# A change to a kernel

A Trainium2 kernel in Tile for eight cores. Each change is traced through the code before it is run; then its result is given, and at the end why.

## The inputs

From the reference program:

~~~python
kernel_name = 'mk_adaln_d1_jaxref_r8_807a4a'
~~~

The reference program's inputs, by name, type and shape, before any split over the cores:

~~~text
L0_attn_x: bfloat16 [16, 256, 128]
L0_attn_W_Q: bfloat16 [128, 128]
L0_attn_W_K: bfloat16 [128, 128]
L0_attn_W_V: bfloat16 [128, 128]
L0_attn_W_O: bfloat16 [128, 128]
L0_ffn_ln_w: bfloat16 [128]
L0_ffn_Wg: bfloat16 [128, 8]
L0_ffn_bg: bfloat16 [8]
L0_ffn_W1a: bfloat16 [8, 128, 512]
L0_ffn_b1a: bfloat16 [8, 512]
L0_ffn_W1b: bfloat16 [8, 128, 512]
L0_ffn_b1b: bfloat16 [8, 512]
L0_ffn_W2: bfloat16 [8, 512, 128]
L0_ffn_b2: bfloat16 [8, 128]
L0_c: bfloat16 [16, 128]
L0_wmod: bfloat16 [128, 768]
~~~

## The kernel

This version passes the check below.

~~~python
from contextlib import ExitStack
import numpy as np
import ml_dtypes
import concourse.bass as bass
import concourse.tile as tile
from concourse import mybir
F32, BF, F16 = mybir.dt.float32, mybir.dt.bfloat16, mybir.dt.float16
A = mybir.AluOpType
AX = mybir.AxisListType
AF = mybir.ActivationFunctionType
def input_shard_spec():
    eight = ("core_a", "core_b", "hbm")
    return {"L0_attn_x": (eight, None, None), "L0_c": (eight, None)}
def _tables():
    theta = 1.0 / 10000.0 ** (np.arange(0, 8, 2, dtype=np.float32) / 8)
    ang = np.outer(np.arange(256, dtype=np.float32), theta)
    ang = np.concatenate([ang, ang], -1)
    cos, sin = np.cos(ang).T, np.sin(ang).T
    tq = np.concatenate([cos, sin, cos, sin], 0)
    tk = np.concatenate([cos, cos, sin, sin], 0)
    return np.stack([np.tile(tq, (4, 1)), np.tile(tk, (4, 1))], 1).astype(np.float16)
def _selections():
    ident = np.eye(128, dtype=np.float32)
    flip = np.zeros((8, 8), np.float32)
    for i in range(4):
        flip[i + 4, i] = -1.0
        flip[i, i + 4] = 1.0
    plain = np.eye(8, dtype=np.float32)
    sel = np.zeros((2, 128, 512), np.float32)
    for h in range(16):
        g, j = divmod(h, 4)
        c0 = g * 128 + j * 32
        for side, parts in enumerate(((plain, flip, plain, flip), (plain, plain, flip, flip))):
            for k, part in enumerate(parts):
                sel[side, 8 * h : 8 * h + 8, c0 + 8 * k : c0 + 8 * k + 8] = part
    return np.concatenate([ident, sel[0], sel[1]], 1).astype(ml_dtypes.bfloat16)
def _masks():
    big = -1e30
    k = np.arange(32)[:, None, None]
    j = np.arange(4)[None, :, None]
    n = np.arange(128)[None, None, :]
    a1 = np.where(32 * j + k > n, big, 0.0)
    rep = np.tile(np.eye(32)[:, None, :], (1, 4, 1))
    oh = np.zeros((32, 4, 128))
    for g in range(4):
        oh[g, g, :] = -1.0
    one = np.concatenate([m.reshape(32, -1) for m in (a1[:, 0:1], rep, oh, a1[:, 1:])], 1)
    a2 = np.where(n > 32 * j + k, big, 0.0).reshape(32, -1)
    tiled = np.tile(one, (4, 1))
    return np.concatenate([tiled[:, 0:768], np.tile(a2, (4, 1)), tiled[:, 768:]], 1).astype(ml_dtypes.bfloat16)
def kernel(tc: tile.TileContext, ins: dict, outs: list) -> None:
    nc = tc.nc
    x_in, out = ins["L0_attn_x"], outs[0]
    V, S, G, T = nc.vector, nc.scalar, nc.gpsimd, nc.tensor
    SCALE = float(1.0 / np.sqrt(8.0))
    SPLIT = 4
    tab_d = nc.inline_tensor(_tables(), name="rope_tables")
    sel_d = nc.inline_tensor(_selections(), name="selections")
    msk_d = nc.inline_tensor(_masks(), name="masks")
    with tc.sbuf_pool(name="const", bufs=1) as C, tc.sbuf_pool(name="work", bufs=2) as W, tc.psum_pool(
        name="ps", bufs=2
    ) as PS, ExitStack() as order:
        EN = mybir.EngineType
        order.enter_context(tc.manual_schedule(engines={EN.PE}))
        def ring(name="r"):
            return PS.tile([128, 2, 512], F32, tag="r", bufs=3, name=name)
        def small(dt=F32, name="m"):
            return PS.tile([128, 512 if dt == F32 else 1024], dt, tag="m", bufs=2, name=name)
        x = C.tile([128, 2, 2, 128], BF, name="x")
        nc.sync.dma_start(out=x[:], in_=x_in.rearrange("b (p i) d -> p b i d", i=2))
        cT = C.tile([128, 2], BF, name="cT")
        S.dma_start(out=cT[:], in_=ins["L0_c"].rearrange("b d -> d b"))
        sel = C.tile([128, 1152], BF, name="sel")
        wqkvo = C.tile([128, 4, 128], BF, name="wqkvo")
        wmod = C.tile([128, 768], BF, name="wmod")
        S.dma_start(out=wqkvo[:, 0, :], in_=ins["L0_attn_W_Q"][:, :])
        nc.sync.dma_start(out=sel[:], in_=sel_d[:, :])
        S.dma_start(out=wmod[:, 0:256], in_=ins["L0_wmod"][:, 0:256])
        S.dma_start(out=wqkvo[:, 1, :], in_=ins["L0_attn_W_K"][:, :])
        tab = C.tile([128, 2, 256], F16, name="tab")
        nc.sync.dma_start(out=tab[:], in_=tab_d[:, :, :])
        msk = C.tile([128, 1664], BF, name="msk")
        nc.sync.dma_start(out=msk[:, 0:1408], in_=msk_d[:, 0:1408])
        nc.sync.dma_start(out=wmod[:, 256:768], in_=ins["L0_wmod"][:, 256:768])
        nc.sync.dma_start(out=wqkvo[:, 2, :], in_=ins["L0_attn_W_V"][:, :])
        nc.sync.dma_start(out=wqkvo[:, 3, :], in_=ins["L0_attn_W_O"][:, :])
        rep = msk[:, 128:256].rearrange("p (g n) -> p g n", g=4)
        oh = msk[:, 256:768].rearrange("p (g n) -> p g n", g=4)
        a2 = msk[:, 768:1280].rearrange("p (j n) -> p j n", j=4)
        a1 = [msk[:, 0:128]] + [msk[:, 1280 + 128 * k : 1408 + 128 * k] for k in range(3)]
        lnw = C.tile([128, 1], BF, name="lnw")
        nc.sync.dma_start(out=lnw[:], in_=ins["L0_ffn_ln_w"].rearrange("(d one) -> d one", one=1))
        wg = C.tile([128, 8], BF, name="wg")
        nc.sync.dma_start(out=wg[:], in_=ins["L0_ffn_Wg"][:, :])
        bg = C.tile([128, 8], BF, name="bg")
        nc.sync.dma_start(out=bg[:], in_=ins["L0_ffn_bg"][:].partition_broadcast(128))
        w1a = [C.tile([128, 512], BF, name=f"w1a{e}") for e in range(8)]
        w1b = [C.tile([128, 512], BF, name=f"w1b{e}") for e in range(8)]
        w2 = [C.tile([128, 4, 128], BF, name=f"w2{e}") for e in range(8)]
        b1a = C.tile([128, 8, 4], BF, name="b1a")
        b1b = C.tile([128, 8, 4], BF, name="b1b")
        b2 = C.tile([8, 128], BF, name="b2")
        nc.sync.dma_start(out=b1a[:], in_=ins["L0_ffn_b1a"].rearrange("e (p c) -> p e c", c=4))
        nc.sync.dma_start(out=b1b[:], in_=ins["L0_ffn_b1b"].rearrange("e (p c) -> p e c", c=4))
        nc.sync.dma_start(out=b2[:], in_=ins["L0_ffn_b2"][:, :])
        for e in range(8):
            nc.sync.dma_start(out=w1a[e][:], in_=ins["L0_ffn_W1a"][e])
            nc.sync.dma_start(out=w1b[e][:], in_=ins["L0_ffn_W1b"][e])
            nc.sync.dma_start(out=w2[e][:], in_=ins["L0_ffn_W2"][e].rearrange("(p c) d -> p c d", c=4))
        nc.sync.dma_start(out=msk[:, 1408:1664], in_=msk_d[:, 1408:1664])
        S.preload_act_table_set("exp_and_others")
        wz = C.tile([128, 512], BF, name="wz")
        V.memset(wz[:], 0.0)
        pwz = small(name="pwz")
        def warm(p, n):
            for _ in range(n):
                T.matmul(p[:, 0:512], wz[:, 0:128], wz[:], start=True, stop=True, skip_group_check=True)
        warm(pwz, 10)
        ident = sel[:, 0:128]
        id16 = C.tile([128, 128], F16, name="id16")
        zero = C.tile([128, 1], F32, name="zero")
        one16 = C.tile([128, 1], F16, name="one16")
        V.memset(one16[:], 1.0)
        va = [C.tile([128, 2, 16, 9], F16, name=f"va{b}") for b in range(2)]
        mz = [C.tile([128, 256], BF, name=f"mz{b}") for b in range(2)]
        for b in range(2):
            G.memset(mz[b][:], 0.0)
            G.memset(va[b][:], 1.0)
        st = C.tile([128, 2, 2, 6], F32, name="st")
        mv = C.tile([128, 2, 2, 2], F32, name="mv")
        z = [C.tile([128, 2, 128], F16, name=f"z{b}") for b in range(2)]
        mhalf = C.tile([128, 2], F32, name="mhalf")
        V.memset(mhalf[:], -0.5)
        def rsqrt(dst, src, eps):
            V.tensor_scalar_add(dst, src, float(eps))
            G.tensor_tensor(dst, dst, mhalf[:], A.pow)
        def ln1(b):
            rs = W.tile([128, 2], F32, name="rs")
            for i in range(2):
                V.bn_stats(st[:, b, i, :], x[:, b, i, :])
            for i in range(2):
                V.bn_aggr(mv[:, b, i, :], st[:, b, i, :])
            rsqrt(rs[:], mv[:, b, :, 1], 1e-5)
            for i in range(2):
                V.tensor_scalar(z[b][:, i, :], x[:, b, i, :], mv[:, b, i, 0:1], rs[:, i : i + 1], A.subtract, A.mult)
        ln1(0)
        V.tensor_copy(id16[:], ident)
        cs = C.tile([128, 2], F32, name="cs")
        S.activation(cs[:], cT[:], AF.Exp, scale=-1.0)
        V.tensor_scalar_add(cs[:], cs[:], 1.0)
        V.reciprocal(cs[:], cs[:])
        sc = C.tile([128, 2], F16, name="sc")
        V.tensor_mul(sc[:], cs[:], cT[:])
        scb = C.tile([128, 2, 128], F16, name="scb")
        G.tensor_copy(scb[:], sc[:].unsqueeze(2).to_broadcast([128, 2, 128]))
        pm = small(name="pm")
        for k in range(2):
            T.matmul(pm[:, 2 * k : 2 * k + 2], wmod[:, k * 128 : (k + 1) * 128], sc[:], start=k == 0, stop=k == 1, skip_group_check=True)
        mT = C.tile([128, 4], F32, name="modT")
        V.tensor_copy(mT[:, 0:2], pm[:, 0:2])
        V.tensor_scalar_add(mT[:, 2:4], pm[:, 2:4], 1.0)
        ln1(1)
        wqk = C.tile([128, 2, 512], BF, name="wqk")
        p = ring("pw")
        for i in range(2):
            T.matmul(p[:, i, :], wqkvo[:, i, :], sel[:, 128 + 512 * i : 640 + 512 * i], start=True, stop=True)
        for i in range(2):
            S.copy(wqk[:, i, :], p[:, i, :])
        h1 = [C.tile([128, 256], F16, name=f"h1{b}") for b in range(2)]
        qt = [C.tile([128, 4, 256], F16, name=f"qt{b}") for b in range(2)]
        kt = [C.tile([128, 4, 256], F16, name=f"kt{b}") for b in range(2)]
        def h1_of(b):
            pz = small(F16, "pz")
            for i in range(2):
                T.transpose(pz[:, i * 128 : (i + 1) * 128], z[b][:, i, :], id16[:])
            dst = h1[b][:].rearrange("d (p i) -> d i p", i=2)
            src = pz[:, 0:256].rearrange("d (i p) -> d i p", i=2)
            if b == 0:
                V.tensor_scalar(dst, src, mT[:, 2 + b : 3 + b], mT[:, b : b + 1], A.mult, A.add)
            else:
                S.activation(dst, src, AF.Identity, bias=mT[:, b : b + 1], scale=mT[:, 2 + b : 3 + b])
        def proj(b, side):
            p = ring("pqk")
            for g in range(4):
                T.matmul(p[:, g // 2, (g % 2) * 256 : (g % 2) * 256 + 256], wqk[:, side, g * 128 : (g + 1) * 128], h1[b][:], start=g % 2 == 0, stop=g % 2 == 1, skip_group_check=True)
            return p[:].rearrange("p k (g s) -> p (k g) s", g=2)
        def tabb(side, lo, hi):
            return tab[:, side : side + 1, lo:hi].to_broadcast([128, 4, hi - lo])
        def rope(dst, src, side, lo, hi):
            V.tensor_tensor(dst[:, :, lo:hi], src[:, :, lo:hi], tabb(side, lo, hi), A.mult)
        def p1_mm(b, slots, js):
            vs = {j: slots[j // 2 % len(slots)][:].rearrange("p j (g i t) -> p j g i t", g=4, i=2)[:, j % 2] for j in js}
            for g in range(4):
                for i in range(2):
                    for j in js:
                        r = slice(32 * j, 32 * j + 32)
                        T.matmul(vs[j][:, g, i, :], qt[b][r, g, i * 128 : (i + 1) * 128], kt[b][r, g, 0:64], start=g == 0 and i == 0, stop=False, skip_group_check=True)
            for c in range(2):
                for j in js:
                    r = slice(32 * j, 32 * j + 32)
                    T.matmul(vs[j][:, :, 0, 32 * c : 32 * c + 32], a1[c][r, :], rep[r, :, :], start=False, stop=c == 1, skip_group_check=True)
        def p1_max(b, h, slot, i):
            dst = mz[b][:].rearrange("p (j k) -> p j k", j=4)[:, 2 * h : 2 * h + 2, 0:8]
            src = slot[:].rearrange("p j (m t) -> p j m t", t=64)
            if i is not None:
                dst = dst.rearrange("p j (g i) -> p j g i", i=2)[:, :, :, i]
                src = slot[:].rearrange("p j (g i t) -> p j g i t", g=4, i=2)[:, :, :, i, :]
            V.tensor_reduce(dst, src, AX.X, A.max)
        def p1_half(b, h):
            slot = ring("p1")
            p1_mm(b, [slot], (2 * h, 2 * h + 1))
            p1_max(b, h, slot, None)
        mrow = [C.tile([128, 2, 128], BF, name=f"mrow{b}") for b in range(2)]
        def m_rows(b, i, bias):
            pt = small(BF, "pt")
            T.transpose(pt[:, 0:128], mz[b][:].rearrange("p (c i) -> p i c", i=2)[:, i, :], ident)
            V.tensor_scalar_add(mrow[b][:, i, :], pt[:, 0:128], bias)
        def p1_true(b):
            mview = mz[b][:].rearrange("p (j g i) -> p j g i", j=4, i=2)
            for i in range(2):
                for tb in range(i + 1):
                    for h in range(2):
                        p = ring("p1")
                        for g in range(4):
                            for jj in range(2):
                                r = slice(64 * h + 32 * jj, 64 * h + 32 * jj + 32)
                                T.matmul(p[:, jj, g * 128 : (g + 1) * 128], qt[b][r, g, i * 128 : (i + 1) * 128], kt[b][r, g, tb * 128 : (tb + 1) * 128], start=g == 0, stop=g == 3 and tb != i, skip_group_check=True)
                        if tb == i:
                            for jt in range(4):
                                for jj in range(2):
                                    r = slice(64 * h + 32 * jj, 64 * h + 32 * jj + 32)
                                    T.matmul(p[:, jj, :].rearrange("p (g n) -> p g n", g=4)[:, :, 32 * jt : 32 * jt + 32], a1[jt][r, :], rep[r, :, :], start=False, stop=jt == 3, skip_group_check=True)
                        dst = mview[:, 2 * h : 2 * h + 2, 0:4, i]
                        ms = W.tile([128, 2, 4], F32, name="ms")
                        V.tensor_reduce(ms[:], p[:].rearrange("p j (g t) -> p j g t", g=4), AX.X, A.max)
                        if tb == 0:
                            V.tensor_copy(dst, ms[:])
                        else:
                            V.tensor_tensor(dst, dst, ms[:], A.max)
        avs, o16 = {}, {}
        den = C.tile([128, 2, 2], F32, name="den")
        def fill(b, i, tb):
            slots = [ring("p2"), ring("p2")]
            for g in range(4):
                for j in range(4):
                    r = slice(32 * j, 32 * j + 32)
                    T.matmul(slots[j // 2][:, j % 2, g * 128 : (g + 1) * 128], kt[b][r, g, tb * 128 : (tb + 1) * 128], qt[b][r, g, i * 128 : (i + 1) * 128], start=g == 0, stop=False, skip_group_check=True)
            for g in range(4):
                for j in range(4):
                    r = slice(32 * j, 32 * j + 32)
                    T.matmul(slots[j // 2][:, j % 2, g * 128 : (g + 1) * 128], oh[r, g, :], mrow[b][r, i, :], start=False, stop=g == 3 and i != tb, skip_group_check=True)
            if i == tb:
                for c in range(4):
                    for j in range(4):
                        r = slice(32 * j, 32 * j + 32)
                        T.matmul(slots[j // 2][:, j % 2, :].rearrange("p (g n) -> p g n", g=4)[:, :, 32 * c : 32 * c + 32], a2[r, c, :], rep[r, :, :], start=False, stop=c == 3, skip_group_check=True)
            ps = []
            for h in range(2):
                pe = W.tile([128, 8, 128], BF, name="pe", bufs=6)
                S.activation(pe[:], slots[h][:].rearrange("p j (g s) -> p (j g) s", g=4), AF.Exp, scale=SCALE)
                ps.append(pe)
            return ps
        def values(b, i, tb, ps):
            if tb == 0:
                avs[i] = small(name="av")
            av = avs[i]
            T.matmul(av[:, 144:512], wz[:, 0:128], wz[:, 0:368], start=tb == 0, stop=False, skip_group_check=True)
            for h in range(2):
                for jj in range(2):
                    for g in range(4):
                        hd = 4 * g + 2 * h + jj
                        T.matmul(av[:, 9 * hd : 9 * hd + 9], ps[h][:, 4 * jj + g, :], va[b][:, tb, hd, :], start=False, stop=tb == i and h + jj + g == 5, skip_group_check=True)
            if tb == i:
                avv = av[:, 0:144].rearrange("p (h k) -> p h k", k=9)
                rd = W.tile([128, 16], F32, name="rd")
                V.reciprocal(rd[:], avv[:, :, 8])
                o = W.tile([128, 16, 8], F16, name="o")
                V.tensor_tensor(o[:], avv[:, :, 0:8], rd[:].unsqueeze(2).to_broadcast([128, 16, 8]), A.mult)
                V.tensor_reduce(den[:, b, i : i + 1], avv[:, :, 8], AX.X, A.max)
                o16[i] = o
        x1 = [C.tile([128, 2, 128], F32, name=f"x1{b}") for b in range(2)]
        xnT = C.tile([128, 2, 256], F16, name="xnT")
        wgt = [C.tile([128, 2, 8], F32, name=f"wgt{b}") for b in range(2)]
        w16 = [C.tile([128, 2, 8], F16, name=f"w16{b}") for b in range(2)]
        acc = [C.tile([128, 2, 128], F32, name=f"acc{b}") for b in range(2)]
        def out_t(b):
            po = small(F16, "po")
            for i in range(2):
                T.transpose(po[:, i * 128 : (i + 1) * 128], o16[i][:].rearrange("p h k -> p (h k)"), id16[:])
            oT = W.tile([128, 256], F16, name="oT")
            (S.copy if b else V.tensor_copy)(oT[:], po[:, 0:256])
            return oT
        def out_proj(b, oT):
            ov_ = oT[:].rearrange("d (p i) -> d i p", i=2)
            px = small(name="px")
            for i in range(2):
                T.matmul(px[:, i * 128 : (i + 1) * 128], ov_[:, i, :], wo[:, b, :], start=i == 0, stop=False, skip_group_check=True)
                T.matmul(px[:, i * 128 : (i + 1) * 128], ident, x[:, b, i, :], start=False, stop=i == 1, skip_group_check=True)
            return px
        def ln2(b, px):
            pv = px[:, 0:256].rearrange("p (i d) -> p i d", i=2)
            st2 = W.tile([128, 2, 6], F32, name="st2")
            mv2 = W.tile([128, 2, 2], F32, name="mv2")
            r2 = W.tile([128, 2], F32, name="r2")
            y = W.tile([128, 2, 128], F32, name="y")
            h = W.tile([128, 2, 128], F16, name="h")
            ss = W.tile([128, 2], F32, name="ss")
            xn = W.tile([128, 2, 128], F16, name="xn")
            for i in range(2):
                V.bn_stats(st2[:, i, :], pv[:, i, :])
            for i in range(2):
                V.bn_aggr(mv2[:, i, :], st2[:, i, :])
            rsqrt(r2[:], mv2[:, :, 1], 1e-5)
            for i in range(2):
                V.scalar_tensor_tensor(y[:, i, :], pv[:, i, :], mv2[:, i, 0:1], cb1[:, b, :], A.subtract, A.mult)
            S.copy(x1[b][:], pv)
            yield
            for i in range(2):
                V.scalar_tensor_tensor(h[:, i, :], y[:, i, :], r2[:, i : i + 1], sb[:, b, :], A.mult, A.add)
            for i in range(2):
                sq = W.tile([128, 128], F16, name="sq")
                V.scalar_tensor_tensor(sq[:], h[:, i, :], 1.0, h[:, i, :], A.mult, A.mult, accum_out=ss[:, i : i + 1])
            rsqrt(ss[:], ss[:], 128.0 * float(np.finfo(np.float32).eps))
            yield
            for i in range(2):
                V.tensor_scalar(xn[:, i, :], h[:, i, :], ss[:, i : i + 1], None, A.mult)
            yield
            pt = small(F16, "pxn")
            for i in range(2):
                T.transpose(pt[:, i * 128 : (i + 1) * 128], xn[:, i, :], id16[:])
            V.tensor_scalar(xnT[:, b, :], pt[:, 0:256], lnw2[:], None, A.mult)
            yield
        wT = [C.tile([8, 256], F16, name=f"wT{b}") for b in range(2)]
        def router(b):
            pl = small(name="pl")
            for i in range(2):
                T.matmul(pl[:, 8 * i : 8 * i + 8], xnT[:, b, i * 128 : (i + 1) * 128], wg[:], start=i == 0, stop=i == 1, skip_group_check=True)
            lg = W.tile([128, 2, 8], F32, name="lg")
            top = W.tile([128, 2, 8], F32, name="top")
            nv = W.tile([128, 2], F32, name="nv")
            ex = W.tile([128, 2, 8], F32, name="ex")
            V.tensor_tensor(lg[:], pl[:, 0:16].rearrange("p (i e) -> p i e", i=2), bg[:].unsqueeze(1).to_broadcast([128, 2, 8]), A.add)
            for i in range(2):
                V.max(top[:, i, :], lg[:, i, :])
            V.tensor_tensor(nv[:], top[:, :, 0], top[:, :, 1], A.add)
            V.scalar_tensor_tensor(ex[:], nv[:].unsqueeze(2).to_broadcast([128, 2, 8]), -0.5, lg[:], A.mult, A.add)
            S.activation(ex[:], ex[:], AF.Tanh, bias=zero[:])
            yield
            V.tensor_scalar(ex[:], ex[:], 0.5, 0.5, A.mult, A.add)
            for i in range(2):
                V.scalar_tensor_tensor(wgt[b][:, i, :], lg[:, i, :], top[:, i, 1:2], ex[:, i, :], A.is_ge, A.mult)
            V.tensor_copy(w16[b][:], wgt[b][:])
            yield
        def gates_t(b):
            pw = small(F16, "pw")
            for i in range(2):
                T.transpose(pw[0:8, i * 128 : (i + 1) * 128], w16[b][:, i, :], id16[:])
            S.copy(wT[b][:], pw[0:8, 0:256])
        def add_bias(b):
            pb = small(name="pb")
            for i in range(2):
                T.matmul(pb[:, i * 128 : (i + 1) * 128], wT[b][:, i * 128 : (i + 1) * 128], b2[:], start=i == 0, stop=i == 1, skip_group_check=True)
            bt = W.tile([128, 2, 128], F32, name="bt")
            S.copy(bt[:], pb[:, 0:256].rearrange("p (i d) -> p i d", i=2))
            G.tensor_tensor(acc[b][:], acc[b][:], bt[:], A.add)
        h1_of(0)
        pq = proj(0, 0)
        rope(qt[0], pq, 0, 0, 256)
        pk = proj(0, 1)
        rope(kt[0], pk, 1, 0, 64)
        h1_of(1)
        s0 = [ring("p1"), ring("p1")]
        p1_mm(0, s0, (0, 1, 2, 3))
        rope(kt[0], pk, 1, 64, 256)
        p1_max(0, 0, s0[0], 0)
        p1_max(0, 1, s0[1], 0)
        p1_max(0, 0, s0[0], 1)
        modb = C.tile([128, 2, 4, 128], F32, name="modb")
        def modulation(b):
            pmb = small(name="pmb")
            warm(pmb, 1)
            T.matmul(pmb[:], scb[:, b, :], wmod[:, 256:768], start=True, stop=True)
            S.copy(modb[:, b, :, :], pmb[:].rearrange("p (k d) -> p k d", k=4))
        qk1 = [C.tile([128, 4, 256], F16, name=f"qk1{k}") for k in range(2)]
        pq1 = proj(1, 0)
        S.copy(qk1[0][:], pq1)
        pvo = small(name="pvo")
        warm(pvo, 2)
        T.matmul(pvo[:, 0:128], wqkvo[:, 2, :], ident, start=True, stop=False, skip_group_check=True)
        T.matmul(pvo[:, 128:256], wqkvo[:, 3, :], ident, start=False, stop=True, skip_group_check=True)
        wv = C.tile([128, 128], BF, name="wv")
        S.copy(wv[:], pvo[:, 0:128])
        woT = C.tile([128, 128], F32, name="woT")
        S.copy(woT[:], pvo[:, 128:256])
        def vals(b):
            pv = small(name="pv")
            warm(pv, 1)
            for i in range(2):
                T.matmul(pv[:, i * 128 : (i + 1) * 128], h1[b][:, i * 128 : (i + 1) * 128], wv[:], start=i == 0, stop=i == 1, skip_group_check=True)
            S.copy(va[b][:, :, :, 0:8], pv[:, 0:256].rearrange("p (q h i) -> p q h i", q=2, h=16))
        BIAS = float(72.0 / SCALE)
        m_rows(0, 0, BIAS)
        p1_max(0, 1, s0[1], 1)
        modulation(0)
        pk1 = proj(1, 1)
        S.copy(qk1[1][:], pk1)
        P = {(0, 0): fill(0, 0, 0)}
        m_rows(0, 1, BIAS)
        V.tensor_tensor(qt[1][:], qk1[0][:], tabb(0, 0, 256), A.mult)
        V.tensor_tensor(kt[1][:], qk1[1][:], tabb(1, 0, 256), A.mult)
        vals(0)
        ga = C.tile([128, 2, 128], F32, name="ga")
        gb = C.tile([128, 2, 128], F32, name="gb")
        wo = C.tile([128, 2, 128], F16, name="wo")
        def clamp(E, dst, raw, nm):
            pos = C.tile([128, 2, 128], F32, name=nm + "pos")
            hi = C.tile([128, 2, 128], F32, name=nm + "hi")
            lo = C.tile([128, 2, 128], F32, name=nm + "lo")
            E.tensor_scalar(pos[:], raw, 0.0, 0.5, A.is_ge, A.mult)
            E.tensor_scalar(hi[:], raw, 0.25, -0.25, A.max, A.add)
            E.tensor_scalar(lo[:], raw, -0.25, 0.25, A.min, A.add)
            E.tensor_scalar(pos[:], pos[:], 1.0, -0.25, A.mult, A.add)
            E.tensor_tensor(hi[:], hi[:], lo[:], A.add)
            E.tensor_tensor(dst[:], hi[:], pos[:], A.add)
        order.enter_context(tc.manual_schedule(engines={EN.DVE, EN.Activation}))
        p1_half(1, 0)
        vals(1)
        modulation(1)
        p1_half(1, 1)
        P[0, 1] = fill(0, 1, 0)
        values(0, 0, 0, P[0, 0])
        for i in range(2):
            m_rows(1, i, BIAS)
        P[0, 2] = fill(0, 1, 1)
        values(0, 1, 0, P[0, 1])
        clamp(V, ga, modb[:, :, 0, :], "ga")
        for b in range(2):
            G.tensor_tensor(wo[:, b, :], woT[:], ga[:, b, :], A.mult)
        cb1 = C.tile([128, 2, 128], F16, name="cb1")
        sb = C.tile([128, 2, 128], F16, name="sb")
        G.tensor_scalar(cb1[:], modb[:, :, 2, :], 1.0, None, A.add)
        G.tensor_copy(sb[:], modb[:, :, 1, :])
        lnw2 = C.tile([128, 1], F32, name="lnw2")
        G.tensor_scalar(lnw2[:], lnw[:], float(np.sqrt(128.0)), None, A.mult)
        P[1, 0] = fill(1, 0, 0)
        values(0, 1, 1, P[0, 2])
        P[1, 1] = fill(1, 1, 0)
        oT0 = out_t(0)
        values(1, 0, 0, P[1, 0])
        l0 = ln2(0, out_proj(0, oT0))
        next(l0)
        P[1, 2] = fill(1, 1, 1)
        next(l0)
        values(1, 1, 0, P[1, 1])
        next(l0)
        values(1, 1, 1, P[1, 2])
        S.activation(zero[:], wz[:, 0:1], AF.Silu)
        next(l0)
        oT1 = out_t(1)
        clamp(G, gb, modb[:, :, 3, :], "gb")
        wgb = [[C.tile([128, 2, 128], F32, name=f"wgb{b}{k}") for k in range(1 + b)] for b in range(2)]
        t1 = [C.tile([128, 2, 128], F32, name=f"t1{b}") for b in range(2)]
        mine = [C.tile([128, 2, 128], BF, name=f"mine{b}") for b in range(2)]
        def ab_mm(e, c, lo, n):
            p = ring("ab")
            xs = xnT[:].rearrange("p b s -> p (b s)")[:, lo : lo + n]
            T.matmul(p[:, 0, 0:n], w1a[e][:].rearrange("p (f c) -> p c f", c=4)[:, c, :], xs, start=True, stop=True)
            T.matmul(p[:, 1, 0:n], w1b[e][:].rearrange("p (f c) -> p c f", c=4)[:, c, :], xs, start=True, stop=True)
            return p
        def ab_glu(p, e, c, n, keep=None):
            s_ = W.tile([128, 512], F16, name="s_", bufs=3)
            S.activation(s_[:, 0:n], p[:, 0, 0:n], AF.Silu, bias=b1a[:, e, c : c + 1])
            u_ = W.tile([128, 512], F16, name="u_", bufs=8) if keep is None else keep[c]
            V.scalar_tensor_tensor(u_[:, 0:n], p[:, 1, 0:n], b1b[:, e, c : c + 1], s_[:, 0:n], A.add, A.mult)
            return u_
        def gate_rows(b, e, k):
            G.tensor_tensor(wgb[b][k][:], gb[:, b : b + 1, :].to_broadcast([128, 2, 128]), wgt[b][:, :, e : e + 1].to_broadcast([128, 2, 128]), A.mult)
        def residual(b):
            G.tensor_tensor(t1[b][:], acc[b][:], gb[:, b : b + 1, :].to_broadcast([128, 2, 128]), A.mult)
            G.tensor_tensor(t1[b][:], t1[b][:], x1[b][:], A.add)
        def down(py, e, us, bs, cs_):
            nt = 2 * len(bs)
            for q in range(nt):
                for c in cs_:
                    T.matmul(py[:, q * 128 : (q + 1) * 128], us[c][:, q * 128 : (q + 1) * 128], w2[e][:, c, :], start=q + c == 0, stop=q == nt - 1 and c == 3, skip_group_check=True)
        def join(e, py, bs, on_act):
            for k, b in enumerate(bs):
                src = py[:, 256 * k : 256 * k + 256].rearrange("p (i d) -> p i d", i=2)
                first_ = e == 0 and b == 0 or e == SPLIT and b == 1
                yw = acc[b] if first_ else W.tile([128, 2, 128], F32, name="yw", bufs=4)
                kind = ends.get((e, b))
                if kind is not None:
                    V.tensor_tensor(yw[:], src, wgb[b][kind][:], A.mult)
                    if kind == 0:
                        V.tensor_tensor(mine[b][:], yw[:], t1[b][:], A.add)
                    else:
                        G.tensor_tensor(t1[b][:], t1[b][:], yw[:], A.add)
                    continue
                if b in on_act:
                    for i in range(2):
                        S.activation(yw[:, i, :], src[:, i, :], AF.Copy, scale=wgt[b][:, i, e : e + 1])
                else:
                    V.tensor_tensor(yw[:], src, wgt[b][:, :, e : e + 1].to_broadcast([128, 2, 128]), A.mult)
                if not first_:
                    G.tensor_tensor(acc[b][:], acc[b][:], yw[:], A.add)
        carry = [C.tile([128, 256], F16, name=f"carry{c}") for c in range(4)]
        def run(items, hooks={}, todo=None, hold=False, begun=()):
            begun = list(begun)
            def at(item, k):
                for f in hooks.get((item, k), ()):
                    f()
            for item, (e, lo, n, bs, on_act) in enumerate(items):
                us, last = [], item == len(items) - 1
                for c in range(4):
                    p = begun.pop(0) if begun else ab_mm(e, c, lo, n)
                    us.append(ab_glu(p, e, c, n, carry if last and hold else None))
                    at(item, c)
                    if c == 1 and todo:
                        py, rest_, e_, us_, bs_, act_ = todo
                        down(py, e_, us_, bs_, rest_)
                        join(e_, py, bs_, act_)
                        at(item, "join")
                if hold and last:
                    return e, us, bs, on_act
                py = small(name="py")
                down(py, e, us, bs, (0, 1))
                at(item, "down")
                todo = (py, (2, 3), e, us, bs, on_act)
            py, rest_, e_, us_, bs_, act_ = todo
            down(py, e_, us_, bs_, rest_)
            join(e_, py, bs_, act_)
        ends = {(7, 0): 0, (SPLIT - 2, 1): 1, (SPLIT - 1, 1): 0}
        first = [(e, 0, 256, (0,), (0,) if e % 2 else ()) for e in range(SPLIT)]
        both = [(e, 0, 512, (0, 1), (1,)) for e in range(SPLIT, 8)]
        rest = [(e, 256, 256, (1,), (1,)) for e in range(SPLIT)]
        flag = C.tile([1, 1], mybir.dt.int32, name="flag")
        def unsafe():
            bad = C.tile([128, 4], F16, name="bad")
            V.tensor_scalar(bad[:], den[:].rearrange("p b i -> p (b i)"), 1e36, None, A.is_gt)
            pf = small(name="pf")
            T.matmul(pf[0:1, 0:4], one16[:], bad[:], start=True, stop=True)
            V.tensor_reduce(flag[:], pf[0:1, 0:4], AX.X, A.max)
        begun = [ab_mm(*first[0][:1], c, *first[0][1:3]) for c in range(2)]
        l1 = ln2(1, out_proj(1, oT1))
        r0 = router(0)
        step = lambda g: (lambda: next(g))
        next(l1)
        next(r0)
        held = run(
            first,
            {
                (0, 1): [step(l1)],
                (0, 2): [step(r0)],
                (0, 3): [step(l1)],
                (0, "down"): [unsafe],
                (1, 1): [step(l1)],
                (2, 3): [lambda: gates_t(0)],
            },
            hold=True,
            begun=begun,
        )
        every = [C.tile([128, 8, 256], BF, name=f"every{b}") for b in range(2)]
        ov = out.rearrange("(r b) (p i) d -> b p r (i d)", b=2, i=2)
        nb = len(both)
        def finish(cc, held):
            def send(b):
                cc.remote_dma_broadcast_einops(every[b][:], mine[b][:].rearrange("p i d -> p (i d)"), remote_sem=cc.sems[b], repeat="R p f -> S p R f")
            run(
                both + rest,
                {
                    (0, 1): [step(r1)],
                    (0, 3): [step(r1)],
                    (1, 1): [lambda: gates_t(1)],
                    (1, 3): [lambda: add_bias(0)],
                    (2, 1): [lambda: add_bias(1), lambda: gate_rows(0, 7, 0)],
                    (nb - 1, 3): [lambda: residual(0)],
                    (nb, "join"): [lambda: send(0)],
                    (nb + 1, 0): [lambda: gate_rows(1, SPLIT - 1, 0), lambda: gate_rows(1, SPLIT - 2, 1)],
                    (nb + 2, 2): [lambda: residual(1)],
                },
                (small(name="py"), (0, 1, 2, 3), *held),
            )
            send(1)
        with tc.collective(replica_groups=[list(range(8))], shared_outs=[every[0][:], every[1][:]], sems=2) as cc:
            reg = nc.values_load(flag[0:1, 0:1], min_val=0, max_val=512)
            with tc.If(reg == 0, preferred_fallthrough_block=True) as safe:
                r1 = router(1)
                finish(cc, held)
            with safe.Else():
                for b in range(2):
                    p1_true(b)
                    for i in range(2):
                        m_rows(b, i, 0.0)
                    for i in range(2):
                        for tb in range(i + 1):
                            values(b, i, tb, fill(b, i, tb))
                    for _ in ln2(b, out_proj(b, out_t(b))):
                        pass
                for _ in router(0):
                    pass
                gates_t(0)
                r1 = router(1)
                finish(cc, run(first, hold=True))
            for b in range(2):
                cc.wait_inc(cc.sems[b], 16, acquire=[every[b][:]])
        for b in range(2):
            for k in range(2):
                (nc.sync, nc.scalar)[k * b].dma_start(out=ov[b, :, 4 * k : 4 * k + 4], in_=every[b][:, 4 * k : 4 * k + 4, :])
~~~

## The check

Each version is built for the chip and then run in the instruction-level simulator with its race detector on. The run must end, and the outputs must be finite and agree with the reference within bounds. A version can fail by a data race, a semaphore race, a deadlock, NaN or inf, wrong values, a read of memory that it has not written, or a refusal by the build. The simulator fills memory that was never written with NaN and refuses most reads of bytes that still belong to an earlier tile. Tile gives a tile its slot at its first write; tiles of one tag take their slots in the order in which the code first writes them, while other ready work may be reordered; a deadlock over slots is found when the kernel is built. The race detector takes semaphore waits and drains, with what follows from them, as order. Queue order serves between TensorE's matmuls and transposes, except in the row-tile case below; on another engine it does not order a compute instruction's write after an earlier compute instruction's read, whatever the distance. It also counts as data races, when nothing orders them, two engines on one PSUM bank and 32-partition quadrant, reads included; two matmuls from different row tiles of one tiling mode into one bank and quadrant; and two Pool instructions in which different Q7 cores both read or both write the same 16 partitions, the cores being counted from each operand's start partition. A wait on an engine's compute instruction covers its earlier compute instructions. Most reads of SBUF or PSUM bytes last written under another tensor's name are refused, padding included.

## Change 1, to the kernel above

~~~diff
--- before.py
+++ after.py
@@ -313,7 +313,6 @@
             rsqrt(r2[:], mv2[:, :, 1], 1e-5)
             for i in range(2):
                 V.scalar_tensor_tensor(y[:, i, :], pv[:, i, :], mv2[:, i, 0:1], cb1[:, b, :], A.subtract, A.mult)
-            S.copy(x1[b][:], pv)
             yield
             for i in range(2):
                 V.scalar_tensor_tensor(h[:, i, :], y[:, i, :], r2[:, i : i + 1], sb[:, b, :], A.mult, A.add)
@@ -321,6 +320,7 @@
                 sq = W.tile([128, 128], F16, name="sq")
                 V.scalar_tensor_tensor(sq[:], h[:, i, :], 1.0, h[:, i, :], A.mult, A.mult, accum_out=ss[:, i : i + 1])
             rsqrt(ss[:], ss[:], 128.0 * float(np.finfo(np.float32).eps))
+            S.copy(x1[b][:], pv)
             yield
             for i in range(2):
                 V.tensor_scalar(xn[:, i, :], h[:, i, :], ss[:, i : i + 1], None, A.mult)
@@ -328,6 +328,7 @@
             pt = small(F16, "pxn")
             for i in range(2):
                 T.transpose(pt[:, i * 128 : (i + 1) * 128], xn[:, i, :], id16[:])
+            yield
             V.tensor_scalar(xnT[:, b, :], pt[:, 0:256], lnw2[:], None, A.mult)
             yield
         wT = [C.tile([8, 256], F16, name=f"wT{b}") for b in range(2)]
@@ -335,6 +336,7 @@
             pl = small(name="pl")
             for i in range(2):
                 T.matmul(pl[:, 8 * i : 8 * i + 8], xnT[:, b, i * 128 : (i + 1) * 128], wg[:], start=i == 0, stop=i == 1, skip_group_check=True)
+            yield
             lg = W.tile([128, 2, 8], F32, name="lg")
             top = W.tile([128, 2, 8], F32, name="top")
             nv = W.tile([128, 2], F32, name="nv")
@@ -344,6 +346,7 @@
                 V.max(top[:, i, :], lg[:, i, :])
             V.tensor_tensor(nv[:], top[:, :, 0], top[:, :, 1], A.add)
             V.scalar_tensor_tensor(ex[:], nv[:].unsqueeze(2).to_broadcast([128, 2, 8]), -0.5, lg[:], A.mult, A.add)
+            yield
             S.activation(ex[:], ex[:], AF.Tanh, bias=zero[:])
             yield
             V.tensor_scalar(ex[:], ex[:], 0.5, 0.5, A.mult, A.add)
@@ -355,14 +358,18 @@
             pw = small(F16, "pw")
             for i in range(2):
                 T.transpose(pw[0:8, i * 128 : (i + 1) * 128], w16[b][:, i, :], id16[:])
+            yield
             S.copy(wT[b][:], pw[0:8, 0:256])
+            yield
         def add_bias(b):
             pb = small(name="pb")
             for i in range(2):
                 T.matmul(pb[:, i * 128 : (i + 1) * 128], wT[b][:, i * 128 : (i + 1) * 128], b2[:], start=i == 0, stop=i == 1, skip_group_check=True)
+            yield
             bt = W.tile([128, 2, 128], F32, name="bt")
             S.copy(bt[:], pb[:, 0:256].rearrange("p (i d) -> p i d", i=2))
             G.tensor_tensor(acc[b][:], acc[b][:], bt[:], A.add)
+            yield
         h1_of(0)
         pq = proj(0, 0)
         rope(qt[0], pq, 0, 0, 256)
@@ -456,6 +463,7 @@
         values(1, 1, 1, P[1, 2])
         S.activation(zero[:], wz[:, 0:1], AF.Silu)
         next(l0)
+        next(l0)
         oT1 = out_t(1)
         clamp(G, gb, modb[:, :, 3, :], "gb")
         wgb = [[C.tile([128, 2, 128], F32, name=f"wgb{b}{k}") for k in range(1 + b)] for b in range(2)]
@@ -483,109 +491,119 @@
             for q in range(nt):
                 for c in cs_:
                     T.matmul(py[:, q * 128 : (q + 1) * 128], us[c][:, q * 128 : (q + 1) * 128], w2[e][:, c, :], start=q + c == 0, stop=q == nt - 1 and c == 3, skip_group_check=True)
-        def join(e, py, bs, on_act):
-            for k, b in enumerate(bs):
-                src = py[:, 256 * k : 256 * k + 256].rearrange("p (i d) -> p i d", i=2)
-                first_ = e == 0 and b == 0 or e == SPLIT and b == 1
-                yw = acc[b] if first_ else W.tile([128, 2, 128], F32, name="yw", bufs=4)
-                kind = ends.get((e, b))
-                if kind is not None:
-                    V.tensor_tensor(yw[:], src, wgb[b][kind][:], A.mult)
-                    if kind == 0:
-                        V.tensor_tensor(mine[b][:], yw[:], t1[b][:], A.add)
-                    else:
-                        G.tensor_tensor(t1[b][:], t1[b][:], yw[:], A.add)
-                    continue
-                if b in on_act:
-                    for i in range(2):
-                        S.activation(yw[:, i, :], src[:, i, :], AF.Copy, scale=wgt[b][:, i, e : e + 1])
+        def gate(e, py, bs, k, act):
+            b = bs[k]
+            src = py[:, 256 * k : 256 * k + 256].rearrange("p (i d) -> p i d", i=2)
+            first_ = e == 0 and b == 0 or e == SPLIT and b == 1
+            yw = acc[b] if first_ else W.tile([128, 2, 128], F32, name="yw", bufs=4)
+            kind = ends.get((e, b))
+            if kind is not None:
+                V.tensor_tensor(yw[:], src, wgb[b][kind][:], A.mult)
+                if kind == 0:
+                    V.tensor_tensor(mine[b][:], yw[:], t1[b][:], A.add)
                 else:
-                    V.tensor_tensor(yw[:], src, wgt[b][:, :, e : e + 1].to_broadcast([128, 2, 128]), A.mult)
-                if not first_:
-                    G.tensor_tensor(acc[b][:], acc[b][:], yw[:], A.add)
+                    G.tensor_tensor(t1[b][:], t1[b][:], yw[:], A.add)
+                return
+            if act:
+                for i in range(2):
+                    S.activation(yw[:, i, :], src[:, i, :], AF.Copy, scale=wgt[b][:, i, e : e + 1])
+            else:
+                V.tensor_tensor(yw[:], src, wgt[b][:, :, e : e + 1].to_broadcast([128, 2, 128]), A.mult)
+            if not first_:
+                G.tensor_tensor(acc[b][:], acc[b][:], yw[:], A.add)
         carry = [C.tile([128, 256], F16, name=f"carry{c}") for c in range(4)]
-        def run(items, hooks={}, todo=None, hold=False, begun=()):
+        steps = [(e, 0, 256, (0,)) for e in range(SPLIT)] + [(e, 0, 512, (0, 1)) for e in range(SPLIT, 8)] + [(e, 256, 256, (1,)) for e in range(SPLIT)]
+        us = {}
+        def slots(lo, hi, hooks, begun=()):
             begun = list(begun)
-            def at(item, k):
-                for f in hooks.get((item, k), ()):
+            pys = {}
+            for k in range(lo, hi):
+                m, c = divmod(k, 4)
+                e, at, n, bs = steps[m]
+                p = begun.pop(0) if begun else ab_mm(e, c, at, n)
+                us[k] = ab_glu(p, e, c, n, carry if m == SPLIT - 1 else None)
+                for q in (4, 6):
+                    d = k - q
+                    if d >= 0 and d % 4 == 0:
+                        finish_step(d // 4, (q - 4, q - 3), pys)
+                for f in hooks.get(k, ()):
                     f()
-            for item, (e, lo, n, bs, on_act) in enumerate(items):
-                us, last = [], item == len(items) - 1
-                for c in range(4):
-                    p = begun.pop(0) if begun else ab_mm(e, c, lo, n)
-                    us.append(ab_glu(p, e, c, n, carry if last and hold else None))
-                    at(item, c)
-                    if c == 1 and todo:
-                        py, rest_, e_, us_, bs_, act_ = todo
-                        down(py, e_, us_, bs_, rest_)
-                        join(e_, py, bs_, act_)
-                        at(item, "join")
-                if hold and last:
-                    return e, us, bs, on_act
-                py = small(name="py")
-                down(py, e, us, bs, (0, 1))
-                at(item, "down")
-                todo = (py, (2, 3), e, us, bs, on_act)
-            py, rest_, e_, us_, bs_, act_ = todo
-            down(py, e_, us_, bs_, rest_)
-            join(e_, py, bs_, act_)
+                d = k - 7
+                if d >= 0 and d % 4 == 0:
+                    gates_of(d // 4, pys, True)
+            if hi == 4 * len(steps):
+                for q in (0, 2):
+                    finish_step(len(steps) - 1, (q, q + 1), pys)
+                gates_of(len(steps) - 1, pys, True)
+        def finish_step(m, cs_, pys):
+            e, at, n, bs = steps[m]
+            if cs_[0] == 0:
+                pys[m] = small(name="py")
+            down(pys[m], e, [us[4 * m + c] for c in range(4)] if cs_[0] else [us[4 * m + c] for c in range(2)], bs, cs_)
+            if cs_[0]:
+                gates_of(m, pys, False)
+        def on_act(m, k):
+            return len(steps[m][3]) == 2 and k == 1 or len(steps[m][3]) == 1 and m % 2 == 0
+        def gates_of(m, pys, act):
+            e, at, n, bs = steps[m]
+            for k in range(len(bs)):
+                if on_act(m, k) and (e, bs[k]) not in ends:
+                    if act:
+                        gate(e, pys[m], bs, k, True)
+                elif not act:
+                    gate(e, pys[m], bs, k, False)
         ends = {(7, 0): 0, (SPLIT - 2, 1): 1, (SPLIT - 1, 1): 0}
-        first = [(e, 0, 256, (0,), (0,) if e % 2 else ()) for e in range(SPLIT)]
-        both = [(e, 0, 512, (0, 1), (1,)) for e in range(SPLIT, 8)]
-        rest = [(e, 256, 256, (1,), (1,)) for e in range(SPLIT)]
         flag = C.tile([1, 1], mybir.dt.int32, name="flag")
         def unsafe():
             bad = C.tile([128, 4], F16, name="bad")
             V.tensor_scalar(bad[:], den[:].rearrange("p b i -> p (b i)"), 1e36, None, A.is_gt)
+            yield
             pf = small(name="pf")
             T.matmul(pf[0:1, 0:4], one16[:], bad[:], start=True, stop=True)
+            yield
             V.tensor_reduce(flag[:], pf[0:1, 0:4], AX.X, A.max)
-        begun = [ab_mm(*first[0][:1], c, *first[0][1:3]) for c in range(2)]
-        l1 = ln2(1, out_proj(1, oT1))
-        r0 = router(0)
-        step = lambda g: (lambda: next(g))
-        next(l1)
-        next(r0)
-        held = run(
-            first,
-            {
-                (0, 1): [step(l1)],
-                (0, 2): [step(r0)],
-                (0, 3): [step(l1)],
-                (0, "down"): [unsafe],
-                (1, 1): [step(l1)],
-                (2, 3): [lambda: gates_t(0)],
-            },
-            hold=True,
-            begun=begun,
+            yield
+        def ahead(n):
+            return [ab_mm(0, c, 0, 256) for c in range(n)]
+        def step(g):
+            return lambda: next(g)
+        begun = ahead(2)
+        l1, r0, r1, ok, g0 = ln2(1, out_proj(1, oT1)), router(0), router(1), unsafe(), gates_t(0)
+        L, R0, R1, U, G0 = step(l1), step(r0), step(r1), step(ok), step(g0)
+        R0()
+        slots(
+            0,
+            16,
+            {0: [L], 1: [L], 2: [R0], 3: [L, R0], 4: [R0], 5: [U], 6: [L], 7: [L], 8: [U], 9: [U, G0], 10: [G0, R1], 11: [R1], 12: [R1], 14: [R1]},
+            begun,
         )
         every = [C.tile([128, 8, 256], BF, name=f"every{b}") for b in range(2)]
         ov = out.rearrange("(r b) (p i) d -> b p r (i d)", b=2, i=2)
-        nb = len(both)
-        def finish(cc, held):
+        def finish(cc):
             def send(b):
                 cc.remote_dma_broadcast_einops(every[b][:], mine[b][:].rearrange("p i d -> p (i d)"), remote_sem=cc.sems[b], repeat="R p f -> S p R f")
-            run(
-                both + rest,
+            G1, B0, B1 = step(gates_t(1)), step(add_bias(0)), step(add_bias(1))
+            slots(
+                16,
+                48,
                 {
-                    (0, 1): [step(r1)],
-                    (0, 3): [step(r1)],
-                    (1, 1): [lambda: gates_t(1)],
-                    (1, 3): [lambda: add_bias(0)],
-                    (2, 1): [lambda: add_bias(1), lambda: gate_rows(0, 7, 0)],
-                    (nb - 1, 3): [lambda: residual(0)],
-                    (nb, "join"): [lambda: send(0)],
-                    (nb + 1, 0): [lambda: gate_rows(1, SPLIT - 1, 0), lambda: gate_rows(1, SPLIT - 2, 1)],
-                    (nb + 2, 2): [lambda: residual(1)],
+                    17: [G1],
+                    18: [G1],
+                    19: [B0, lambda: gate_rows(0, 7, 0)],
+                    20: [B0],
+                    24: [B1],
+                    25: [B1],
+                    32: [lambda: residual(0)],
+                    35: [lambda: send(0)],
+                    37: [lambda: gate_rows(1, SPLIT - 1, 0), lambda: gate_rows(1, SPLIT - 2, 1)],
+                    43: [lambda: residual(1)],
                 },
-                (small(name="py"), (0, 1, 2, 3), *held),
             )
             send(1)
         with tc.collective(replica_groups=[list(range(8))], shared_outs=[every[0][:], every[1][:]], sems=2) as cc:
             reg = nc.values_load(flag[0:1, 0:1], min_val=0, max_val=512)
             with tc.If(reg == 0, preferred_fallthrough_block=True) as safe:
-                r1 = router(1)
-                finish(cc, held)
+                finish(cc)
             with safe.Else():
                 for b in range(2):
                     p1_true(b)
@@ -594,13 +612,13 @@
                     for i in range(2):
                         for tb in range(i + 1):
                             values(b, i, tb, fill(b, i, tb))
-                    for _ in ln2(b, out_proj(b, out_t(b))):
-                        pass
-                for _ in router(0):
+                    for g in (ln2(b, out_proj(b, out_t(b))), router(b)):
+                        for _ in g:
+                            pass
+                for _ in gates_t(0):
                     pass
-                gates_t(0)
-                r1 = router(1)
-                finish(cc, run(first, hold=True))
+                slots(0, 16, {})
+                finish(cc)
             for b in range(2):
                 cc.wait_inc(cc.sems[b], 16, acquire=[every[b][:]])
         for b in range(2):
~~~

### Trace

1. The diff, hunk by hunk.
   - `ln2`: the `S.copy` of `px` (tag "m") into `x1[b]` moves into the second part, and a yield now follows the transposes into `pxn` (five yields).
   - `router`: yields after the `pl` matmuls and before Tanh (four).
   - `gates_t`, `add_bias`: become generators with two yields each.
   - One more `next(l0)`.
   - `join` becomes `gate` for one b; `run` becomes `slots`, `finish_step`, `on_act` and `gates_of` over `steps`; `us` outlives a call and `pys` is local to one.
   - `unsafe` becomes a generator with three yields.
   - New hook tables for 0..15 and 16..47. `router(1)` leaves the If. The Else drains its generators.

2. Does any `next` run past a last yield, or leave a tail unrun? `l0` gets four old calls and one new, five for five. L sits at 0, 1, 3, 6, 7: five. R0 is called once before `slots`, then at 2, 3, 4: four. R1 at 10, 11, 12, 14: four. U at 5, 8, 9: three. G0 at 9, 10; G1 at 17, 18; B0 at 19, 20; B1 at 24, 25: two each. The Else uses `for` loops to exhaustion. No StopIteration, no dropped tail.

3. Which step is finished when? `d = k - q` with q = 4 gives chunks (0,1) at k = 4m+4; q = 6 gives (2,3) at 4m+6; `d = k - 7` gives the ACT gate at 4m+7. In `slots(0, 16)`: m=0 at 4, 6, 7; m=1 at 8, 10, 11; m=2 at 12, 14, 15. Step 3 remains for the second call: k=16 has d=12 and allocates `pys[3]` in that call's own dictionary, k=18 finishes it, k=19 is the ACT pass. k=16 with q=6 gives 10 and k=17 gives 13 and 11, none divisible by 4, so no missing `pys[2]` is asked for. m=10 goes at 44, 46, 47. m=11 falls outside the loop and `if hi == 4 * len(steps)` does it. Every step is done exactly once.

4. Is a gate omitted or doubled? In `gates_of`, an ACT entry outside `ends` is done only with `act` true, all others only with `act` false. (2,1) is m=10, even and single, so `on_act` holds, but `not in ends` fails and the `elif not act` arm does it on DVE at 46. (3,1) at the end, (7,0) at 34. Once each.

5. Accumulation in PSUM. `down` has `start=q + c == 0`: the first matmul of chunks (0,1) clears the bank's bits, later columns overwrite, and chunks (2,3) add. For cs_ = (0,1) the list has two entries, indices 0 and 1; for (2,3) it has four. The whole bank stays with one py throughout, so nothing else clears its bits.

6. Is `acc` initialised before it is added to? acc[0]: e=0, b=0 is m=0, on ACT at k=7, after wgt[0] (slot 4). The next is m=1 at k=10. acc[1]: e=4, b=1 is m=4, ACT at k=23; B1 adds at 25, after it. B0 adds to acc[0] at 20. residual(0) at 32 follows (6,0) at 30; residual(1) at 43 follows (7,1) at 35, (0,1) at 39 and (1,1) at 42. t1[1] then takes (2,1) at 46, and `mine[1]` uses it at the end. wgb[0][0] is filled at 19 for 34; wgb[1][0] and wgb[1][1] at 37 for the end and 46, matching kinds 0 and 1. send(0) at 35 follows mine[0] at 34. All eight experts and the bias enter each row once.

7. Tag "m" has two slots and PE order is manual, so can a first write wait on something behind it on PE? In order:
   - px and pl fill both. px is last read by ACT at slot 1, pl by DVE at 2.
   - k=4 py0; k=6 pxn beside it, read at 7; py0 read by ACT at 7.
   - k=8 py1, then pf; k=9 `U` reduces pf, then G0 writes pw while py1 lives until 10.
   
   Must pw take py1's slot, as strict alternation would give? That would put pw's transposes ahead of the downs at k=10 on PE, a deadlock. The scheduler allocates from a free pool, though, and pf's slot has been freed by its reduce. The passing `run` already needs that: py, then pf, then pxn at (1,1), before the rest of py's downs. So pw takes pf's slot.

8. The rest of tag "m". k=10: py1 read by DVE, pw copied by ACT, then R1's pl; read at 11. py2 at 12, done at 15. py3 at 16, pw at 17, both released at 18. pb at 19; py4 at 20 beside it, pb read right after; py4 read at 22 and 23. py5 and pb at 24, pb read at 25. Afterwards one py at a time. Never three live.

9. The earlier region, with the later copy of px for b=0: av(i=0) is read before px comes; `values(1, 1, 0)` takes that slot; the second `next(l0)`, before it, already copies x1[0], so pxn finds px's slot. The copy on ACT sits behind the exps of `fill(1, 1, 1)`, whose PE work precedes `values(1, 1, 0)`. No cycle.

10. Do PE operands come from earlier slots? pxn needs xn (DVE, 3); pf needs bad (5); pw needs w16[0] (4); pl needs xnT[:, 1] (7) at 10; G1 needs w16[1] (14) at 17; B0 needs wT[0] (ACT, 10); B1 needs wT[1] (ACT, 18). Step 4's downs at 20 and 22 need u_ from 16 to 19. All precede.

11. Do u_ tiles survive? With bufs=8, tile k+8 replaces tile k. Tile 4m is last read at 4m+4 and tile 4m+3 at 4m+6, both before their replacement; step 3 uses `carry`. "s_" (3) and "ab" (ring, 3) are consumed in the slot that makes them, apart from two begun tiles, which fit.

12. Across the If: carry, acc, wgt and xnT are const tiles. The safe branch reads carry through `us[12..15]`. In the Else, `slots(0, 16, {})` rewrites the same carry tiles and reruns acc[0] from its first write; keys 16..47 left from tracing the safe branch are overwritten by `us[k] =` before use. `pys` is fresh. wgt[1] and w16[1] from R1 are rewritten by the Else's `router(b)`. flag is written at slot 9, before `values_load`.

13. Operand legality and collisions. ACT gates with `scale=wgt[...]` reading PSUM existed already; the GpSimd adds touch only SBUF. The Trainium skill's PSUM page makes any two engines on one bank and quadrant an error; here px is read by DVE and ACT, and a py by DVE (b=0) and ACT (b=1). Each pair is within one tile, and Tile serialises same-bank accesses of two engines within a tensor. Different tiles that are live at the same time never share a bank.

14. Names: `first`, `both`, `rest`, `nb`, `held`, `join` and `run` have no remaining use. `slots` inside `fill` and `p1_mm` is local. `L`, `U`, `R0`, `G0` do not overwrite T, V, S, G, W, C or A.

15. Weighing: no fault was found. The riskiest new access is pw's first write at slot 9 with py1 live; the reduce of pf ahead of it (`9: [U, G0]`) closes it, given the free pool. Some risk remains in slot handling at the If boundary, whose builder code is not printed. The forecast is a pass.

Verdict before the run: it passes the check (chance of passing: 87 in 100).

### Result

The version passed the check.

## Why change 1 passed

A near version deadlocked:

~~~text
concourse.bass_interp.DeadlockException: Deadlock detected!
Tile pw_1083 (needed by I-1084, InstMatmult from kernel.py::360) is waiting for a slot of tag 'm' of pool 'ps' (bufs=2); all of that tag's slots are held by pf_1081, py_1076.
If the tiles on a line above must be live at the same time, raise bufs= for their tag or give some of them another tag.
Core 0, ins I-1085, InstMatmult from kernel.py::360 deadlocked waiting for instruction I-1084, InstMatmult from kernel.py::360 to start in instruction I-1085
Core 0, ins I-1087, InstMatmult from kernel.py::474 deadlocked waiting for instruction I-1085, InstMatmult from kernel.py::360 to start in instruction I-1087
[cut]
~~~

From that version to this one:

~~~diff
--- before.py
+++ after.py
@@ -464,4 +464,5 @@
         S.activation(zero[:], wz[:, 0:1], AF.Silu)
         next(l0)
+        next(l0)
         oT1 = out_t(1)
         clamp(G, gb, modb[:, :, 3, :], "gb")
@@ -574,5 +575,5 @@
             0,
             16,
-            {0: [L], 1: [L], 2: [R0], 3: [L, R0], 4: [R0], 5: [U], 6: [L], 7: [L], 8: [U, G0], 9: [U, G0], 10: [R1], 11: [R1], 12: [R1], 14: [R1]},
+            {0: [L], 1: [L], 2: [R0], 3: [L, R0], 4: [R0], 5: [U], 6: [L], 7: [L], 8: [U], 9: [U, G0], 10: [G0, R1], 11: [R1], 12: [R1], 14: [R1]},
             begun,
         )
@@ -591,6 +592,6 @@
                     19: [B0, lambda: gate_rows(0, 7, 0)],
                     20: [B0],
-                    21: [B1],
-                    22: [B1],
+                    24: [B1],
+                    25: [B1],
                     32: [lambda: residual(0)],
                     35: [lambda: send(0)],
~~~

The fragile place is tag "m", with its two slots, at chunks 8 and 9. At 8 `finish_step` gives a slot to py (m=1, not gated until chunk 10), and the second `U` writes pf in the other. The transposes of `gates_t(0)` then need pw, which can only take pf's slot. This version writes `8: [U], 9: [U, G0]`: `V.tensor_reduce(flag[:], ...)` precedes pw's first write. That reduce waits only on pf's matmul and on DVE work up to chunk 9, fed by `ab_mm` matmuls earlier on PE, so the slot comes free.

The near version had `8: [U, G0], 9: [U, G0]`. There pw's transposes stand before chunk 9's `ab_mm` on PE, while the reduce stands after chunk 9's `ab_glu` on DVE. Both engines keep code order under `manual_schedule`: pw waits for pf's reduce, the reduce for `ab_glu`, that for `ab_mm`, and that for pw. The message names pw_1083 waiting and pf_1081 and py_1076 holding; I-1087 is likely an `ab_mm` matmul.

The rule is from the code and the message: where no other slot of the tag can come free, a tile needing a slot must not precede, in its engine's fixed order, work that the holder's last reader waits for.

On a chip. No chip run of this version is shown, and a pass in the simulator leaves that open.

The trace in hindsight. Step 7 decided it: it names pw with py1 live and closes it by the reduce of pf placed ahead, though it does not spell out the DVE-to-PE cycle that a pw one chunk earlier would form. One false count: step 11, "tile k+8 replaces tile k". Chunks 12 to 15 write `carry`, so tiles 4 to 11 are replaced at k+12 (tile 8 by chunk 20); the conclusion stands. Steps 7 and 15 rested on the free pool and on the unprinted If boundary; the pass settles both for the build.

To carry over. When a software pipeline is split into finer hooks under a manual schedule, list the live tiles of each small tag at every hook, and check that the last reader of the slot to be reused comes, on its own engine, before work fed by later instructions of the waiting engine.
